# Pacing of the indirect row gathers on the Pool queue, and wider Vector instructions for the one-hot and dense-operand builds

A Trainium2 kernel in raw Bass, reviewed for correctness before it was run.

## The reference

~~~python
import numpy as np
import jax
import jax.numpy as jnp
def _softmax(x, axis=-1):
    return jax.nn.softmax(x, axis=axis)
def _gelu(x):
    return jax.nn.gelu(x, approximate=True)
def _silu(x):
    return jax.nn.silu(x)
def _sigmoid(x):
    return jax.nn.sigmoid(x)
def _layernorm(x, axis=-1, eps=1e-05):
    m = jnp.mean(x, axis=axis, keepdims=True)
    v = jnp.var(x, axis=axis, keepdims=True)
    return (x - m) / jnp.sqrt(v + eps)
def _scatter_add(tgt, idx, src, axis=0):
    return tgt.at[idx].add(src)
def _segment_sum(src, seg, n):
    return jax.ops.segment_sum(src, seg, n)
kernel_name = 'mk_gnn_preln_d4_gnn_r32_57c94d'
def setup_inputs(seed: int=0):
    np.random.seed(seed)
    _w = jnp.asarray
    def _rec_inputs():
        import jax
        import jax.numpy as jnp
        _gk = jax.random.key(seed)
        x = -0.000202 + 1 * jax.random.normal(jax.random.fold_in(_gk, 1), (3125, 64), jnp.float32)
        src = jax.random.randint(jax.random.fold_in(_gk, 2), (50000,), 0, 3125, jnp.int32)
        dst = jnp.minimum((3125 * jax.random.uniform(jax.random.fold_in(_gk, 3), (50000,)) ** 2.0).astype(jnp.int32), 99999)
        _o = jnp.argsort(dst, stable=True)
        src = src[_o]
        dst = dst[_o]
        edge_attr_16 = 0.000196303 + 1.00016 * jax.random.normal(jax.random.fold_in(_gk, 12), (50000, 16), jnp.float32)
        edge_attr_3 = 0.000669165 + 0.999965 * jax.random.normal(jax.random.fold_in(_gk, 13), (50000, 3), jnp.float32)
        edge_weight = jax.random.uniform(jax.random.fold_in(_gk, 15), (50000,), jnp.float32, 0.0, 1)
        return (x, src, dst, edge_attr_16, edge_attr_3, edge_weight)
    x, src, dst, edge_attr_16, edge_attr_3, edge_weight = _rec_inputs()
    def _L0_gnn_setup():
        import jax, jax.numpy as jnp
        import numpy as np
        N, E = (3125, 50000)
        IN_DIM, EMBED_DIM, EDGE_DIM = (64, 64, 16)
        EPS = 0.0
        key = jax.random.key(seed)
        ks = jax.random.split(key, 10)
        s = lambda fan_in: 1.0 / np.sqrt(fan_in)
        return {'x': jax.random.normal(ks[0], (N, IN_DIM), dtype=jnp.float32), 'edge_index': jax.random.randint(ks[1], (2, E), 0, N, dtype=jnp.int64), 'edge_attr': jax.random.normal(ks[2], (E, EDGE_DIM), dtype=jnp.float32), 'We': jax.random.uniform(ks[3], (EDGE_DIM, IN_DIM), jnp.float32, -s(EDGE_DIM), s(EDGE_DIM)), 'be': jax.random.uniform(ks[4], (IN_DIM,), jnp.float32, -s(EDGE_DIM), s(EDGE_DIM)), 'W1': jax.random.uniform(ks[5], (IN_DIM, EMBED_DIM), jnp.float32, -s(IN_DIM), s(IN_DIM)), 'b1': jax.random.uniform(ks[6], (EMBED_DIM,), jnp.float32, -s(IN_DIM), s(IN_DIM)), 'W2': jax.random.uniform(ks[7], (EMBED_DIM, EMBED_DIM), jnp.float32, -s(EMBED_DIM), s(EMBED_DIM)), 'b2': jax.random.uniform(ks[8], (EMBED_DIM,), jnp.float32, -s(EMBED_DIM), s(EMBED_DIM))}
    _L0_gnn_all = _L0_gnn_setup()
    _L0_gnn_in = {k: v for k, v in _L0_gnn_all.items() if k in ('We', 'be', 'W1', 'b1', 'W2', 'b2')}
    del _L0_gnn_all
    def _L1_gnn_setup():
        import jax, jax.numpy as jnp
        import numpy as np
        N = 3125
        E = 100000
        D = 64
        K = 10
        ALPHA = 0.1
        key = jax.random.key(seed)
        k1, k2, k3, k4 = jax.random.split(key, 4)
        feat = jax.random.normal(k1, (N, D), dtype=jnp.float32)
        src = jax.random.randint(k2, (E,), 0, N, dtype=jnp.int32)
        dst = jax.random.randint(k3, (E,), 0, N, dtype=jnp.int32)
        edge_weight = jax.random.uniform(k4, (E,), dtype=jnp.float32)
        return {'feat': feat, 'edge_weight': edge_weight, 'src': src, 'dst': dst}
    _L1_gnn_all = _L1_gnn_setup()
    _L1_gnn_in = {k: v for k, v in _L1_gnn_all.items() if k in ()}
    del _L1_gnn_all
    def _L2_gnn_setup():
        import jax, jax.numpy as jnp
        import numpy as np
        N, E = (50000, 25000)
        C, ED, L = (64, 3, 3)
        EPS = 1e-05
        def _layer_norm(h, g, b):
            mu = jnp.mean(h, axis=-1, keepdims=True)
            var = jnp.var(h, axis=-1, keepdims=True)
            return (h - mu) * jax.lax.rsqrt(var + EPS) * g + b
        key = jax.random.key(seed)
        ks = jax.random.split(key, 20)
        s = 0.1
        inp = {'x': jax.random.normal(ks[0], (N, C), dtype=jnp.float32), 'edge_index': jax.random.randint(ks[1], (2, E), 0, N, dtype=jnp.int64), 'edge_attr': jax.random.normal(ks[2], (E, ED), dtype=jnp.float32), 'W_node': jax.random.normal(ks[3], (L, C, C), dtype=jnp.float32) * s, 'W_e1': jax.random.normal(ks[4], (L, ED, C), dtype=jnp.float32) * s, 'b_e1': jnp.zeros((L, C), dtype=jnp.float32), 'W_e2': jax.random.normal(ks[5], (L, C, C), dtype=jnp.float32) * s, 'b_e2': jnp.zeros((L, C), dtype=jnp.float32), 'Wa1': jax.random.normal(ks[6], (L, 2 * C + ED, C), dtype=jnp.float32) * s, 'ba1': jnp.zeros((L, C), dtype=jnp.float32), 'Wa2': jax.random.normal(ks[7], (L, C, 1), dtype=jnp.float32) * s, 'ba2': jnp.zeros((L, 1), dtype=jnp.float32), 'bias': jnp.zeros((L, C), dtype=jnp.float32), 'ln_g': jnp.ones((L, C), dtype=jnp.float32), 'ln_b': jnp.zeros((L, C), dtype=jnp.float32)}
        return inp
    _L2_gnn_all = _L2_gnn_setup()
    _L2_gnn_in = {k: v for k, v in _L2_gnn_all.items() if k in ('W_node', 'W_e1', 'b_e1', 'W_e2', 'b_e2', 'Wa1', 'ba1', 'Wa2', 'ba2', 'bias', 'ln_g', 'ln_b')}
    del _L2_gnn_all
    def _L3_gnn_setup():
        import jax, jax.numpy as jnp
        import numpy as np
        N_NODES = 3125
        N_EDGES = 50000
        C_IN = 64
        C_OUT = 64
        BN_EPS = 1e-05
        key = jax.random.key(seed)
        k1, k2, k3, k4, k5 = jax.random.split(key, 5)
        x_bk_c = jax.random.normal(k1, (N_NODES, C_IN), dtype=jnp.float32)
        edge_index_batched = jax.random.randint(k2, (2, N_EDGES), 0, N_NODES, dtype=jnp.int64)
        W = jax.random.normal(k3, (C_OUT, 2 * C_IN), dtype=jnp.float32) / np.sqrt(2 * C_IN)
        bn_gamma = jnp.ones((C_OUT,), dtype=jnp.float32)
        bn_beta = jnp.zeros((C_OUT,), dtype=jnp.float32)
        bn_mean = 0.1 * jax.random.normal(k4, (C_OUT,), dtype=jnp.float32)
        bn_var = jnp.abs(1.0 + 0.1 * jax.random.normal(k5, (C_OUT,), dtype=jnp.float32))
        return {'x_bk_c': x_bk_c, 'edge_index_batched': edge_index_batched, 'W': W, 'bn_gamma': bn_gamma, 'bn_beta': bn_beta, 'bn_mean': bn_mean, 'bn_var': bn_var}
    _L3_gnn_all = _L3_gnn_setup()
    _L3_gnn_in = {k: v for k, v in _L3_gnn_all.items() if k in ('W', 'bn_gamma', 'bn_beta', 'bn_mean', 'bn_var')}
    del _L3_gnn_all
    return {'x': x, 'src': src, 'dst': dst, 'edge_attr_16': edge_attr_16, 'edge_attr_3': edge_attr_3, 'edge_weight': edge_weight, 'L0_gnn_We': _L0_gnn_in['We'], 'L0_gnn_be': _L0_gnn_in['be'], 'L0_gnn_W1': _L0_gnn_in['W1'], 'L0_gnn_b1': _L0_gnn_in['b1'], 'L0_gnn_W2': _L0_gnn_in['W2'], 'L0_gnn_b2': _L0_gnn_in['b2'], 'L2_gnn_W_node': _L2_gnn_in['W_node'], 'L2_gnn_W_e1': _L2_gnn_in['W_e1'], 'L2_gnn_b_e1': _L2_gnn_in['b_e1'], 'L2_gnn_W_e2': _L2_gnn_in['W_e2'], 'L2_gnn_b_e2': _L2_gnn_in['b_e2'], 'L2_gnn_Wa1': _L2_gnn_in['Wa1'], 'L2_gnn_ba1': _L2_gnn_in['ba1'], 'L2_gnn_Wa2': _L2_gnn_in['Wa2'], 'L2_gnn_ba2': _L2_gnn_in['ba2'], 'L2_gnn_bias': _L2_gnn_in['bias'], 'L2_gnn_ln_g': _L2_gnn_in['ln_g'], 'L2_gnn_ln_b': _L2_gnn_in['ln_b'], 'L3_gnn_W': _L3_gnn_in['W'], 'L3_gnn_bn_gamma': _L3_gnn_in['bn_gamma'], 'L3_gnn_bn_beta': _L3_gnn_in['bn_beta'], 'L3_gnn_bn_mean': _L3_gnn_in['bn_mean'], 'L3_gnn_bn_var': _L3_gnn_in['bn_var']}
def reference(x, src, dst, edge_attr_16, edge_attr_3, edge_weight, L0_gnn_We, L0_gnn_be, L0_gnn_W1, L0_gnn_b1, L0_gnn_W2, L0_gnn_b2, L2_gnn_W_node, L2_gnn_W_e1, L2_gnn_b_e1, L2_gnn_W_e2, L2_gnn_b_e2, L2_gnn_Wa1, L2_gnn_ba1, L2_gnn_Wa2, L2_gnn_ba2, L2_gnn_bias, L2_gnn_ln_g, L2_gnn_ln_b, L3_gnn_W, L3_gnn_bn_gamma, L3_gnn_bn_beta, L3_gnn_bn_mean, L3_gnn_bn_var):
    import jax
    import jax.numpy as jnp
    def _L0_gnn_ref(x, edge_index, edge_attr, We, be, W1, b1, W2, b2):
        import jax, jax.numpy as jnp
        import numpy as np
        N, E = (3125, 50000)
        IN_DIM, EMBED_DIM, EDGE_DIM = (64, 64, 16)
        EPS = 0.0
        src, dst = (edge_index[0], edge_index[1])
        e = edge_attr @ We + be
        msg = jax.nn.relu(x[src] + e)
        aggr = jax.ops.segment_sum(msg, dst, num_segments=x.shape[0])
        h = (1.0 + EPS) * x + aggr
        h = jax.nn.gelu(h @ W1 + b1, approximate=False)
        return h @ W2 + b2
    def _L1_gnn_ref(feat, edge_weight, src, dst):
        import jax, jax.numpy as jnp
        import numpy as np
        N = 3125
        E = 100000
        D = 64
        K = 10
        ALPHA = 0.1
        n = feat.shape[0]
        loop = jnp.arange(n, dtype=src.dtype)
        s = jnp.concatenate([src, loop])
        d = jnp.concatenate([dst, loop])
        w = jnp.concatenate([edge_weight, jnp.ones((n,), feat.dtype)])
        deg_out = jax.ops.segment_sum(w, s, num_segments=n)
        deg_in = jax.ops.segment_sum(w, d, num_segments=n)
        inv_sqrt_out = jnp.where(deg_out > 0, jax.lax.rsqrt(deg_out), 0.0)
        inv_sqrt_in = jnp.where(deg_in > 0, jax.lax.rsqrt(deg_in), 0.0)
        wn = w * inv_sqrt_out[s] * inv_sqrt_in[d]
        feat_0 = feat
        def step(h, _):
            agg = jax.ops.segment_sum(h[s] * wn[:, None], d, num_segments=n)
            return ((1.0 - ALPHA) * agg + ALPHA * feat_0, None)
        h, _ = jax.lax.scan(step, feat, None, length=K)
        return h
    def _L2_gnn_ref(x, edge_index, edge_attr, W_node, W_e1, b_e1, W_e2, b_e2, Wa1, ba1, Wa2, ba2, bias, ln_g, ln_b):
        import jax, jax.numpy as jnp
        import numpy as np
        N, E = (50000, 25000)
        C, ED, L = (64, 3, 3)
        EPS = 1e-05
        def _layer_norm(h, g, b):
            mu = jnp.mean(h, axis=-1, keepdims=True)
            var = jnp.var(h, axis=-1, keepdims=True)
            return (h - mu) * jax.lax.rsqrt(var + EPS) * g + b
        src = edge_index[0]
        dst = edge_index[1]
        n = x.shape[0]
        h = x
        for l in range(W_node.shape[0]):
            h_in = h
            hx = h @ W_node[l]
            ef = jax.nn.relu(edge_attr @ W_e1[l] + b_e1[l]) @ W_e2[l] + b_e2[l]
            xi = hx[dst]
            xj = hx[src]
            att_in = jnp.concatenate([xi, xj, edge_attr], axis=-1)
            a = jax.nn.sigmoid(jax.nn.relu(att_in @ Wa1[l] + ba1[l]) @ Wa2[l] + ba2[l])
            msg = a * (xj + ef)
            out = jax.ops.segment_sum(msg, dst, num_segments=n) + bias[l]
            out = _layer_norm(out, ln_g[l], ln_b[l])
            if l < W_node.shape[0] - 1:
                out = jax.nn.relu(out)
            h = out + h_in
        return h
    def _L3_gnn_ref(x_bk_c, edge_index_batched, W, bn_gamma, bn_beta, bn_mean, bn_var):
        import jax, jax.numpy as jnp
        import numpy as np
        N_NODES = 3125
        N_EDGES = 50000
        C_IN = 64
        C_OUT = 64
        BN_EPS = 1e-05
        row = edge_index_batched[0]
        col = edge_index_batched[1]
        x_i = x_bk_c[row]
        x_j = x_bk_c[col]
        e = jnp.concatenate((x_i, x_j - x_i), axis=1)
        h = jnp.einsum('ec,oc->eo', e, W)
        inv = bn_gamma * jax.lax.rsqrt(bn_var + BN_EPS)
        h = h * inv + (bn_beta - bn_mean * inv)
        h = h * jax.nn.sigmoid(h)
        x_out = jax.ops.segment_sum(h, row, num_segments=x_bk_c.shape[0])
        return x_out
    edge_index = jnp.stack([src, dst])
    h = jnp.maximum(_layernorm(x, axis=-1), 0.0)
    x = x + _L0_gnn_ref(h, edge_index, edge_attr_16, L0_gnn_We, L0_gnn_be, L0_gnn_W1, L0_gnn_b1, L0_gnn_W2, L0_gnn_b2)
    h = jnp.maximum(_layernorm(x, axis=-1), 0.0)
    x = x + _L1_gnn_ref(h, edge_weight, src, dst)
    h = jnp.maximum(_layernorm(x, axis=-1), 0.0)
    x = x + _L2_gnn_ref(h, edge_index, edge_attr_3, L2_gnn_W_node, L2_gnn_W_e1, L2_gnn_b_e1, L2_gnn_W_e2, L2_gnn_b_e2, L2_gnn_Wa1, L2_gnn_ba1, L2_gnn_Wa2, L2_gnn_ba2, L2_gnn_bias, L2_gnn_ln_g, L2_gnn_ln_b)
    h = jnp.maximum(_layernorm(x, axis=-1), 0.0)
    x = x + _L3_gnn_ref(h, edge_index, L3_gnn_W, L3_gnn_bn_gamma, L3_gnn_bn_beta, L3_gnn_bn_mean, L3_gnn_bn_var)
    return x
_drawn_inputs = setup_inputs
def setup_inputs(seed=0):
    import zlib
    import numpy as np
    out = dict(_drawn_inputs(seed))
    spreads = {'L2_gnn_b_e1': (0.0, 0.307),
     'L2_gnn_b_e2': (0.0, 0.1),
     'L2_gnn_ba1': (0.0, 0.8),
     'L2_gnn_ba2': (0.0, 0.8),
     'L2_gnn_bias': (0.0, 0.519),
     'L2_gnn_ln_g': (1.0, 0.2),
     'L2_gnn_ln_b': (0.0, 0.1),
     'L3_gnn_bn_gamma': (1.0, 0.2),
     'L3_gnn_bn_beta': (0.0, 0.1)}
    factors = {'edge_attr_3': 3.197,
     'edge_weight': 4.115,
     'L0_gnn_b1': 3.156,
     'L2_gnn_W_e1': 2.993,
     'L2_gnn_Wa1': 8.0,
     'L2_gnn_Wa2': 8.0}
    for name, (base, spread) in spreads.items():
        noise = np.random.default_rng([zlib.crc32(name.encode()), seed]).standard_normal(out[name].shape)
        drawn = base * np.exp(spread * noise) if base else spread * noise
        out[name] = jnp.asarray(drawn.astype(out[name].dtype))
    for name, factor in factors.items():
        out[name] = (out[name] * factor).astype(out[name].dtype)
    return out
~~~

## The kernel before

This version passed the check below.

Parts that the change does not touch are left out, as marked.

~~~python
from contextlib import ExitStack
import concourse.bass as bass
from concourse import mybir
F32 = mybir.dt.float32
BF16 = mybir.dt.bfloat16
F16 = mybir.dt.float16
I16 = mybir.dt.int16
I32 = mybir.dt.int32
ALU = mybir.AluOpType
ACT = mybir.ActivationFunctionType
AX_X = mybir.AxisListType.X
N, E, D = 3125, 50000, 64
LO, HI = 125, 25
EP, EJ = 125, 400
DA, DB = 16, 3
T = 416
K = 4
U = 8
CH = 4
UC = U // CH
CT = K * UC
BODY = K * U
NB = T // BODY
assert NB * BODY == T and T >= E // 128 + HI
R = 4
STEPS, ALPHA = 10, 0.1
LAYERS = 3
LN_EPS = 1e-5
C = 24
C_ATT3, C_ONE, C_W, C_KEY, C_OTHER = DA, DA + DB, DA + DB + 1, DA + DB + 2, DA + DB + 3
C2, C2_KEY, C2_OTHER = 4, 0, 1
SG = 8
G2 = EJ // SG // 2
ROUND = 12582912.0
CB = 4
CG = -(-HI // CB)
CW = CB * LO
BINS = HI * CG
PER2 = 11
PER_U = (5, 6)
PER_BODY = PER2 * U // 2
STEPS_D = NB * PER_BODY
TABLE_W = 576
assert STEPS_D >= T - 1 + BINS - HI and STEPS_D <= TABLE_W and HI - (CG - 1) * CB == 1
EV = 2
EO = 4
DB0 = 6
NR = 8
GROUPS = (3, 3, 3, 3, 2, 3)
NG = len(GROUPS)
GROUP_AT = [NR + sum(GROUPS[:g]) for g in range(NG)]
assert NR + sum(GROUPS) == HI and GROUPS[-1] * CW <= HI * D
LATE_G = min(g for g in range(NG) if GROUP_AT[g] + GROUPS[g] > (CG - 2) * CB)
TURN_BANK = (6, 7, 5)
assert NR <= (CG - 2) * CB
GR, GC, GP = 4, EJ // 4, 32
CHUNKS = [4] + [8] * 12
CHUNK_AT = [sum(CHUNKS[:c]) for c in range(len(CHUNKS))]
NC_ = len(CHUNKS)
CR = max(CHUNKS)
assert sum(CHUNKS) == GC and GR * CHUNKS[0] == 2 * SG and CR * GR == 2 * 2 * SG
JR = 8
EP_L0, EP_L2, EP_L3 = 0, 1, 1 + LAYERS
AB, AP, MW = 7, 68, 96
assert (AB - 1) * AP + MW <= 512 and 4 * AB >= HI and AP > D
ACC_LAST = (HI - 1) // AB * 512 + (HI - 1) % AB * AP
QB = 4
NQ = -(-HI // QB)
def gnn_kernel(nc, x, src, dst, edge_attr_16, edge_attr_3, edge_weight,
# ... lines 70 to 72 left out
    with ExitStack() as ctx:
        def sb(name, shape, dt=F32):
            return ctx.enter_context(nc.sbuf_tensor(name, shape, dt))
        def sem(name):
            return ctx.enter_context(nc.semaphore(name))
        rows_dst = nc.dram_tensor("rows_dst", [128 * T, C], F32).ap()
        rows_src = nc.dram_tensor("rows_src", [128 * T, C2], F32).ap()
        dense = nc.dram_tensor("dense", [CG, 128, HI, CW], F32).ap()
        table = nc.dram_tensor("table", [N, D], F32).ap()
        table2 = nc.dram_tensor("table2", [N, 2 * D], F32).ap()
        pair_rows = nc.dram_tensor("pair_rows", [GR, GC, EP], F16).ap()
        dst_rows = nc.dram_tensor("dst_rows", [GR, GC, EP], F16).ap()
        steps_of = nc.dram_tensor("steps_of", [3, BINS + 1], F32).ap()
        starts = nc.dram_tensor("starts", [2, HI], F32).ap()
# ... lines 87 to 150 left out
        WORDS = 35700
# ... lines 152 to 168 left out
        TABLES = 4 * TABLE_W + BINS + 1
        KEEP_FROM = WORDS - TABLES - HI * (CG * CB)
# ... lines 171 to 280 left out
        ps = ctx.enter_context(nc.psum_tensor("ps", [128, 8, 512], F32))
# ... lines 282 to 284 left out
        def projected_bank(q, side, width):
            return ps[0:LO, q % 3 * 2 + side, 0:QB // 2 * width].rearrange("p (j c) -> p j c", c=width)
        def projected(q, first, last, width):
            n = count_of(q)
            if n == 1:
                return ps[0:LO, q % 3 * 2, first:last].unsqueeze(1)
            return ps[0:LO, q % 3 * 2:q % 3 * 2 + 2, 0:QB // 2 * width].rearrange("p i (j c) -> p j i c", c=width)[:, :, :, first:last]
        def group_of(a, q, first=0, last=D):
            a = a[:, q * QB:q * QB + count_of(q), first:last]
            return a if count_of(q) == 1 else a.rearrange("p (j i) c -> p j i c", i=2)
# ... lines 295 to 308 left out
        FB = HI // AB
# ... lines 310 to 317 left out
        LT = 3 * D
# ... lines 319 to 443 left out
        LW = 9 + 4 * K
        def norm_loads(l):
            return [(biasr[:], bias2[l].partition_broadcast(LO)), (lngr[:], ln_g[l].partition_broadcast(LO)),
                    (lnbr[:], ln_b[l].partition_broadcast(LO))]
        def hold(eng, semaphore, value):
            eng.wait_ge(semaphore, value)
            eng.sem_inc(held, 1)
# ... lines 451 to 471 left out
        def over_units(ops, turn):
# ... lines 473 to 477 left out
            for u in range(U):
                turn(NB - 1, u, 2, u + 1 < U)
        def of(array, v):
            return array[:, v % R]
        block = ctx.enter_context(nc.Block())
        @block.sync
        def _(sp):
# ... lines 485 to 529 left out
            for x in range(3):
                sp.dma_start(steps_of[x:x + 1, 0:1], zero).then_inc(starts_out, 16)
            sp.dma_start(starts[0].unsqueeze(1), d_start[0:HI, :]).then_inc(starts_out, 16)
            sp.dma_start(starts[1].unsqueeze(0), start_of[0:1, :]).then_inc(starts_out, 16)
            sp.wait_ge(starts_out, 16 * 8)
            for h, (b0, n) in enumerate(((0, LO), (LO, BINS - LO))):
                for x, first in enumerate((1, 1, 1, 0, 0)):
                    sp.dma_start(bin_col[0:n, 2 * x + h:2 * x + h + 1],
                                 steps_of[(0, 1, 2, 1, 2)[x], first + b0:first + b0 + n].unsqueeze(1)).then_inc(starts_in, 16)
            for x in range(2):
                sp.dma_start(start_col[0:HI, x:x + 1], starts[x].unsqueeze(1)).then_inc(starts_in, 16)
            sp.dma_start(bin_end_f[:, 0:BINS - 1], steps_of[0:1, 2:BINS + 1]).then_inc(starts_in, 16)
            def write_projected(to, frm, ph):
# ... lines 543 to 551 left out
            def stream(ep, frm, to):
                view = frm.rearrange("(p t) c -> p t c", p=128)
                with sp.Fori(0, NB) as i:
                    m = ep * NB + i
                    for c in range(CH):
                        sp.wait_ge(slots_free, m * U + (c + 1) * UC)
                        sp.dma_start(to[:, c, :, :], view[:, bass.ds(i * BODY + c * CT, CT), :]).then_inc(pay_in[c], 16)
            table_sb = table.rearrange("(p h) d -> p h d", p=LO)
            table2_sb = table2.rearrange("(p h) d -> p h d", p=LO)
# ... lines 561 to 576 left out
            with sp.Fori(0, STEPS) as s:
                with sp.Fori(0, CG - 1) as c:
                    for g in range(NG):
                        sp.wait_ge(slot_used, (s * (CG - 1) + c) * NG + (g + 1))
                        if g == NG - 1:
                            sp.wait_ge(last_slot_free, 1)
                        sp.dma_start(slots[g], dense[bass.ds(c, 1), :, GROUP_AT[g]:GROUP_AT[g] + GROUPS[g], :].rearrange(
                            "o p b w -> (o p) b w")).then_inc(slot_in[g], 16)
            for l in range(LAYERS):
# ... lines 586 to 601 left out
        def _(pool):
# ... lines 603 to 611 left out
            nc.gpsimd.memset(bin_col[:], 0.0)
            pool.drain()
            pool.sem_inc(consts, 1)
            nc.gpsimd.memset(stage[:, :, :, 0:C_ONE], 0.0)
            nc.gpsimd.memset(stage[:, :, :, C_ONE:C_ONE + 1], 1.0)
# ... lines 617 to 627 left out
            nc.gpsimd.memset(fill2[:, :, C2_KEY + 1:C2], 0.0)
            pool.drain()
            pool.sem_inc(consts, 1)
            def scatter(n, to, copies, places, width, other=None):
                def prepare(i, h, wait):
                    js = bass.ds((i * 2 + h) * SG, SG)
                    if wait:
                        hold(pool, scattered[h], (i + n * G2) * (16 * SG))
                    for lo_c, hi_c, part in copies:
                        if hi_c is None and lo_c == other:
                            nc.gpsimd.tensor_copy(stage[:, h, :, lo_c].bitcast(I32), part[:, js])
                        elif hi_c is None:
                            nc.gpsimd.tensor_copy(stage[:, h, :, lo_c], part[:, js])
                        else:
                            nc.gpsimd.tensor_copy(stage[:, h, :, lo_c:hi_c], part[:, js, 0:hi_c - lo_c])
                    nc.gpsimd.tensor_copy(stage_at[:, h, :], places[:, js]).then_inc(staged, 1)
                def send(h, columns):
                    for j in columns:
                        nc.gpsimd.indirect_dma_start(
                            to, bass.IndirectOffsetOnAxis(ap=stage_at[:, h, j:j + 1], axis=0),
                            stage[:, h, j, 0:width], None).then_inc(scattered[h], 16)
                def two_groups(i, first, last):
                    for h in range(2):
                        hold(pool, staged, (i + n * G2) * 2 + (h + 1))
                        send(h, range(SG // 2))
                        if h == 0:
                            prepare(i, 1, not first)
                        elif not last:
                            prepare(i + 1, 0, True)
                        send(h, range(SG // 2, SG))
                prepare(0, 0, n > 0)
                two_groups(0, n == 0, False)
                with pool.Fori(1, G2 - 1) as i:
                    two_groups(i, False, False)
                two_groups(G2 - 1, False, True)
            def scatter_dst():
                for q in range(2 * G2):
                    h, j0 = q % 2, q * SG
                    pool.wait_ge(staged, q + 1)
                    pool.wait_ge(placed, next(c for c in range(NC_) if j0 + SG <= GR * (CHUNK_AT[c] + CHUNKS[c])) + 1)
                    for j in range(SG):
                        nc.gpsimd.indirect_dma_start(
                            rows_dst, bass.IndirectOffsetOnAxis(ap=pos_dst[:, j0 + j:j0 + j + 1], axis=0),
                            stage[:, h, j, :], None).then_inc(scattered[h], 16)
            def gather(ep, p, c_other, frm, width):
                hold(pool, table_in, 32 * (NQ * ep + 1))
                with pool.Fori(0, NB) as i:
                    m = ep * NB + i
                    for c in range(CH):
                        pool.wait_ge(pay_in[c], 16 * (m + 1))
                        hold(pool, slots_free, m * U + (c + 1) * UC)
                        for u in range(c * U // CH, (c + 1) * U // CH):
                            for k in range(K):
                                j = (u * K + k) % CT
                                nc.gpsimd.indirect_dma_start(
                                    rows[:, u, k, 0:width], None, frm,
                                    bass.IndirectOffsetOnAxis(ap=p[:, c, j, c_other:c_other + 1].bitcast(I32), axis=0)).then_inc(gathered[u], 16)
            pool.wait_ge(filled, 16 * 8)
            scatter_dst()
            gather(EP_L0, pay, C_OTHER, table, D)
            pool.wait_ge(src_filled, 16 * 4)
            pool.wait_ge(made_rows, 1)
            pool.wait_ge(placed, 2 * NC_)
            scatter(1, rows_src, [(C2_KEY, None, lo_src[:]), (C2_OTHER, None, dst_f[:])], pos_src[:], C2, C2_OTHER)
            for l in range(LAYERS):
                gather(l + EP_L2, pay, C_OTHER, table2, 2 * D)
            gather(EP_L3, pay2, C2_OTHER, table, D)
        @block.vector
        def _(v):
            done = [0]
            def link(ins):
                done[0] += 1
                ins.then_inc(dve_step, 1)
                v.wait_ge(dve_step, done[0])
            def steps(loop, count, index):
                start, n = done[0], [0]
                def link_in(ins):
                    n[0] += 1
                    ins.then_inc(dve_step, 1)
                    v.wait_ge(dve_step, index * count + (start + n[0]))
                return link_in
            def over_d(a):
                return a.unsqueeze(2).to_broadcast([LO, HI, D])
            def over_hi(a):
                return a.unsqueeze(1).to_broadcast([LO, HI, D])
            sqrts = [0]
            def layer_norm(link, frm, to, tmp, n):
                link(nc.vector.tensor_reduce(mean[:], frm, AX_X, ALU.add))
                link(nc.vector.tensor_scalar(mean[:], mean[:], 1.0 / D, None, ALU.mult))
                link(nc.vector.tensor_tensor(to, frm, over_d(mean[:]), ALU.subtract))
                link(nc.vector.tensor_tensor(tmp, to, to, ALU.mult))
                link(nc.vector.tensor_reduce(var[:], tmp, AX_X, ALU.add))
                nc.vector.tensor_scalar(var[:], var[:], 1.0 / D, LN_EPS, ALU.mult, ALU.add).then_inc(sqrt_in, 1)
                v.wait_ge(sqrt_out, n + 1)
                link(nc.vector.reciprocal(rstd[:], rstd[:]))
                link(nc.vector.tensor_tensor(to, to, over_d(rstd[:]), ALU.mult))
            LN_LINKS = 7
            v.sem_inc(proj_read, 1)
            v.sem_inc(layer_w_free, 1)
# ... lines 727 to 730 left out
            nc.vector.memset(zeros_b[:], 0.0)
            nc.vector.tensor_copy(iota_row_b[:], iota_row[:])
            nc.vector.tensor_copy(iota_col_h[:], iota_t[:, 0:CW])
            nc.vector.tensor_scalar(ident_b[:], iota_row[:], iota_p[:, 0:1], None, ALU.is_equal)
            nc.vector.tensor_scalar(tri, iota_row[0:EP, 0:EP], iota_p[0:EP, 0:1], None, ALU.is_lt)
            link(nc.vector.tensor_scalar(ident[:], iota_row[:], iota_p[:, 0:1], None, ALU.is_equal))
            v.sem_inc(dve_consts, 1)
            v.wait_ge(loaded0, 16 * 2)
# ... lines 739 to 747 left out
            for q in range(4):
                js = slice(q * GC, (q + 1) * GC)
                if q >= 2:
                    v.wait_ge(counted, (GC * (q - 1) + 20 * GR - 1) // (20 * GR))
                nc.vector.tensor_tensor(dst_one[:, q % 2], hib[:, 1, js].unsqueeze(2).to_broadcast([EP, GC, GP]),
                                        iota_row_b[0:EP, 0:GP].unsqueeze(1).to_broadcast([EP, GC, GP]), ALU.is_equal)
                nc.vector.tensor_tensor(src_one[:, js, :], hib[:, 0, js].unsqueeze(2).to_broadcast([EP, GC, HI]),
                                        iota_row_b[0:EP, 0:HI].unsqueeze(1).to_broadcast([EP, GC, HI]),
                                        ALU.is_equal).then_inc(ones_made, 1)
            link(nc.vector.tensor_scalar(g_of[:], iota_p[:], 1.0 / GP, -(0.5 - 0.5 / GP), ALU.mult, ALU.add))
            link(nc.vector.tensor_scalar(g_of[:], g_of[:], ROUND, None, ALU.add))
            link(nc.vector.tensor_scalar(g_of[:], g_of[:], -ROUND, None, ALU.add))
            link(nc.vector.scalar_tensor_tensor(p32[:], g_of[:], -float(GP), iota_p[:], ALU.mult, ALU.add))
            nc.vector.tensor_scalar(same_d, iota_d, p32[:, 0:1], None, ALU.is_equal)
            link(nc.vector.tensor_scalar(d_before, iota_d[0:HI, :], p32[0:HI, 0:1], None, ALU.is_gt))
            link(nc.vector.scalar_tensor_tensor(earlier_g, iota_g, g_of[:, 0:1], same_d, ALU.is_gt, ALU.mult))
            done_tiles = [0]
            def compare(upto):
                for j in range(done_tiles[0], upto):
                    r, g = divmod(j, GR)
                    c = next(x for x in range(NC_) if r < CHUNK_AT[x] + CHUNKS[x])
                    if r == CHUNK_AT[c] and g == 0:
                        v.wait_ge(pair_loaded[c % 2], 16 * (c // 2 + 1))
                    if j % (JR // 2) == 0 and j >= JR:
                        v.wait_ge(compared, j - JR // 2)
                    at = (r - CHUNK_AT[c]) * EP
                    nc.vector.scalar_tensor_tensor(junk[:, j % JR, :], pair_in[:, c % 2, g, at:at + EP], pair[:, j:j + 1], tri,
                                                   ALU.is_equal, ALU.mult, accum_out=in_tile[:, j:j + 1]).then_inc(compared, 1)
                done_tiles[0] = max(done_tiles[0], upto)
            def whole_tiles(to, count):
# ... lines 778 to 782 left out
            flat_earlier = earlier.rearrange("p s r -> p (s r)")
            link(nc.vector.tensor_tensor_scan(flat_earlier, ones_b[:, 0:1].to_broadcast([128, HI * (GC + 1)]), flat_earlier, 0.0,
                                              ALU.mult, ALU.add))
            nc.vector.tensor_tensor(here, earlier[:, :, GC], earlier[:, :, 0], ALU.subtract).then_inc(here_ready, 1)
# ... lines 787 to 803 left out
            def look_up(m):
# ... lines 805 to 809 left out
                nc.vector.tensor_scalar(dst_oneT[:, m % 2, 0:n * EP], dst_in[:, m % 2, 0:n * EP], p32[:, 0:1], None,
                                        ALU.is_equal).then_inc(oneT_ready, 1)
                nc.vector.tensor_tensor(looked[:, m % 2, :, 0:n], earlier[:, :, r0:r0 + n],
                                        base[:, m // NC_, :].unsqueeze(2).to_broadcast([128, HI, n]), ALU.add).then_inc(looked_ready, 1)
            def place(order, to):
                look_up(order * NC_)
# ... lines 816 to 858 left out
            link(nc.vector.tensor_tensor(bnr[:, 1, :], bnr[:, 1, :], bnr[:, 2, :], ALU.subtract))
            link(nc.vector.tensor_tensor(w3d[:, 0], w3s[:, 0:D].unsqueeze(1).to_broadcast([D, 2, D]),
                                         w3s[:, D:2 * D].unsqueeze(1).to_broadcast([D, 2, D]), ALU.subtract))
            link(nc.vector.tensor_scalar(w3d[:, 0], w3d[:, 0], bnc[:, 0:1], None, ALU.mult))
            nc.vector.tensor_scalar(w3d[:, 1], w3s[:, D:2 * D].unsqueeze(1).to_broadcast([D, 2, D]), bnc[:, 0:1], None,
                                    ALU.mult).then_inc(w3_ready, 1)
            v.wait_ge(w3_turned, 1)
# ... lines 866 to 900 left out
            link(nc.vector.tensor_scalar(turn_of, turn_of, -ROUND, None, ALU.add))
            link(nc.vector.scalar_tensor_tensor(turn_of, turn_of, -float(EV), bin_of, ALU.mult, ALU.add))
            link(nc.vector.tensor_scalar(bank_of, turn_of, 512.0, float(DB0 * 512), ALU.mult, ALU.add))
            link(nc.vector.tensor_scalar(need, bin_of, 1.0, None, ALU.add))
            for x, to, most in ((1, tile_of, T - 1), (2, key_of, CG * T - 1)):
                link(nc.vector.tensor_tensor(turn_of.rearrange(two, b=2), step_sums(x), iota_t[0:1, :].rearrange(two, b=2), ALU.add))
                link(nc.vector.tensor_scalar(to, turn_of, float(most), None, ALU.min))
            for x in range(2):
                ins = nc.vector.tensor_scalar(begun[0:HI, x, 0:T], iota_t[0:HI, 0:T], start_col[0:HI, x:x + 1], None, ALU.is_ge)
            ins.then_inc(starts_ready, 1)
            v.wait_ge(starts_summed, 2)
            for side, bank in ((1, 5), (0, 6)):
                block_of, bank_no = bin_of[:, 0:T], turn_of[:, 0:T]
                link(nc.vector.tensor_scalar(block_of, ps[0:1, bank, 0:T], -1.0, None, ALU.add))
                link(nc.vector.tensor_scalar(tab_at[:, side, :], block_of, float(3 * D), None, ALU.mult))
                link(nc.vector.tensor_scalar(bank_no, block_of, 1.0 / AB, -(0.5 - 0.5 / AB), ALU.mult, ALU.add))
                link(nc.vector.tensor_scalar(bank_no, bank_no, ROUND, None, ALU.add))
                link(nc.vector.tensor_scalar(bank_no, bank_no, -ROUND, float(512 - AB * AP), ALU.add, ALU.mult))
                link(nc.vector.scalar_tensor_tensor(acc_at[:, side, :], block_of, float(AP), bank_no, ALU.mult, ALU.add))
            link(nc.vector.tensor_scalar(bin_end[:, 0:BINS - 1], bin_end_f[:, 0:BINS - 1], float(PER2), None, ALU.add))
            link(nc.vector.memset(bin_end[:, BINS - 1:BINS], STEPS_D + PER2))
            v.sem_inc(blk_ready, 1)
            src_bits = all_rows[:, :, C_OTHER].bitcast(I32)
            v.wait_ge(all_in, 16 * 4)
            nc.vector.tensor_copy(w_left[:, 0, :], all_rows[:, :, C_W])
            link(nc.vector.tensor_copy(src_all, src_bits))
            link(nc.vector.tensor_scalar(lo_col, src_all, 1.0 / HI, -0.48, ALU.mult, ALU.add))
            link(nc.vector.tensor_scalar(lo_col, lo_col, ROUND, None, ALU.add))
            link(nc.vector.tensor_scalar(lo_col, lo_col, -ROUND, None, ALU.add))
            link(nc.vector.scalar_tensor_tensor(src_blk, lo_col, -float(HI), src_all, ALU.mult, ALU.add))
            link(nc.vector.scalar_tensor_tensor(src_blk, src_blk, float(LO), all_rows[:, :, C_KEY], ALU.mult, ALU.add))
            for g in range(CG):
                nc.vector.tensor_scalar(rel_key[:, g, :], src_blk, float(-g * CW), None, ALU.add)
            for part in range(3):
                link(nc.vector.tensor_copy(w_parts[:, :, part], w_left[:, part, :]))
                if part < 2:
                    link(nc.vector.tensor_tensor(w_left[:, part + 1, :], w_left[:, part, :], w_parts[:, :, part], ALU.subtract))
            flat_keys = rel_key.rearrange("p g t -> p (g t)")
            operand_at, fetch_operands = fours(v, {"tile": (tile_of, 0, T - 1), "key": (key_of, 0, CG * T - 1)})
            def dense_operands(i, u):
                first = first_step(u)
                for k in range(PER_U[u % 2]):
                    slot = (first + k) % PER2
                    tile_at, key_at = operand_at["tile", first + k], operand_at["key", first + k]
                    v.wait_ge(built, i * PER_BODY + (first + k + 1))
                    if (first + k) % 2:
                        nc.vector.scalar_tensor_tensor(
                            lhs[:, slot], iota_row_b[:].unsqueeze(1).to_broadcast([128, 3, 128]), lo_col[:, bass.ds(tile_at, 1)],
                            w_parts[:, bass.ds(tile_at, 1), :].rearrange("p o c -> p (o c)").unsqueeze(2).to_broadcast([128, 3, 128]),
                            ALU.is_equal, ALU.mult)
                    else:
                        for part in range(3):
                            nc.vector.tensor_scalar(lhs[:, slot, part, :], iota_row_b[:], lo_col[:, bass.ds(tile_at, 1)],
                                                    w_left[:, part, bass.ds(tile_at, 1)], ALU.is_equal, ALU.mult)
                    nc.vector.tensor_scalar(rhs[:, slot, :], iota_col_h[:], flat_keys[:, bass.ds(key_at, 1)], None,
                                            ALU.is_equal).then_inc(op_ready, 1)
            def one_hots(m, v_, p, c_key, weights, turned):
                c = v_ % U // UC
                if v_ % UC == 0:
                    v.wait_ge(pay_in[c], 16 * (m + (v_ // U + 1)))
                v.wait_ge(slots_free, m * U + (v_ + U - R + 1))
                j0 = v_ * K % CT
                if weights:
                    nc.vector.tensor_copy(of(msg, v_)[:, :, D], p[:, c, j0:j0 + K, C_W])
                for k in range(K):
                    key_at = p[:, c, j0 + k, c_key:c_key + 1]
                    if turned:
                        nc.vector.tensor_scalar(of(ohb, v_)[:, k, :], iota_row_b[:], key_at, None, ALU.is_equal)
                    ins = nc.vector.tensor_scalar(of(oh, v_)[:, k, :], iota_row_b[:], key_at, None, ALU.is_equal)
                ins.then_inc(oh_ready, 1)
            def by_two(a):
                return a.rearrange("p (q k) d -> p q k d", q=2)
            def add_local_rows(m, v_, n1, edge):
                v.wait_ge(lin_ready, m * U + (v_ + 1))
                v.wait_ge(gathered[v_ % U], 16 * K * (m + 1))
                to, at_ = (1, D) if edge else (0, 0)
                sums = by_two(of(s1, v_)[:, to])
                nc.vector.tensor_tensor(sums, local_ps[:, :, :, 0], by_two(rows[:, v_ % U, :, at_:at_ + D]), ALU.add).then_inc(add_a, 1)
                if edge:
                    nc.vector.tensor_tensor(by_two(of(s1, v_)[:, 0]), edge_ps, by_two(rows[:, v_ % U, :, 0:D]), ALU.add)
                v.wait_ge(add_a, n1 + 1)
                nc.vector.tensor_tensor(sums, sums, local_ps[:, :, :, 1], ALU.add).then_inc(add_b, 1)
                v.wait_ge(add_b, n1 + 1)
                nc.vector.tensor_tensor(sums, sums, local_ps[:, :, :, 2], ALU.add).then_inc(sum_ready, 1)
            v.wait_ge(pay_in[0], 16)
            link(nc.vector.memset(msg, 0.0))
            def turn_keys(i, v_):
                v.wait_ge(tr_ready, i * U + (v_ + 1))
                nc.vector.tensor_copy(of(payT, v_), payT0(v_)).then_inc(payT_ready, 1)
            def turn0(i, u, before, more):
                if u == 0:
                    fetch_operands(i, u)
                if before == 0:
                    one_hots(i, u, pay, C_KEY, True, False)
                    turn_keys(i, u)
                if more:
                    one_hots(i, u + 1, pay, C_KEY, True, False)
                dense_operands(i, u)
                if u + 1 < U:
                    fetch_operands(i, u + 1)
                if more:
                    turn_keys(i, u + 1)
                v.wait_ge(lin_ready, i * U + (u + 1))
                nc.vector.tensor_scalar(of(msg, u)[:, :, 0:D], lin(u), 0.0, None, ALU.max).then_inc(msg_ready, 1)
            over_units(v, turn0)
            v.sem_inc(sum_ready, NB * U)
            v.wait_ge(acc_done, 1)
            v.wait_ge(bank_free, EV + BINS)
            nc.vector.tensor_reduce(deg[:, 0, :], deg_parts[0:LO].rearrange("p d s -> p s d")[:, 0:HI, :], AX_X, ALU.add)
            nc.vector.tensor_copy(deg[:, 1, 0:FB * AB].rearrange("p (g b) -> p g b", g=FB), acc_full[:, :, :, D])
            nc.vector.tensor_copy(deg[:, 1, FB * AB:HI], acc_rest[:, :, D])
            nc.vector.tensor_tensor(in_full(hs), in_full(hs), acc_full[:, :, :, 0:D], ALU.add)
            nc.vector.tensor_tensor(in_rest(hs), in_rest(hs), acc_rest[:, :, 0:D], ALU.add).then_inc(acc_read, 1)
# ... lines 1014 to 1047 left out
            start = done[0]
            def next_h(n, bank, first, count, h, h_next):
                bl = bass.ds(first, count)
                sums = ps[0:LO, bank, 0:count * 2 * D].rearrange("p (k c) -> p k c", k=count)
                v.wait_ge(turned, n + 3)
                nc.vector.tensor_tensor(t2[:, bl, :], h[:, bl, :], sums[:, :, 0:D], ALU.add).then_inc(dve_step, 1)
                v.wait_ge(dve_step, n * 2 + (start + 1))
                nc.vector.tensor_tensor(t2[:, bl, :], t2[:, bl, :], sums[:, :, D:2 * D], ALU.add).then_inc(turned_read, 1)
                v.wait_ge(turned_read, n + 2)
                nc.vector.tensor_tensor(kept_sums[:, 0:count, :], t2[:, bl, :], keep[:, bl].unsqueeze(2).to_broadcast([LO, count, D]),
                                        ALU.mult).then_inc(dve_step, 1)
                v.wait_ge(dve_step, n * 2 + (start + 2))
# ... lines 1060 to 1073 left out
            COUNT = 9 + LN_LINKS
            for l in range(LAYERS):
# ... lines 1076 to 1081 left out
                v.wait_ge(layer_w, 16 * LW * (l + 1))
                lk(nc.vector.tensor_copy(floor[:], floors[:, bass.ds(l, 1)]))
                v.sem_inc(hs_ready, 1)
                hold(v, table_in, 32 * (NQ * l + 1))
                for q in range(NQ):
                    v.wait_ge(proj_done, groups_before(l + 1) + (q + 2))
# ... lines 1088 to 1102 left out
                def turn2(i, u, before, more):
# ... lines 1104 to 1115 left out
                    v.wait_ge(zr_ready, n1 + 1)
                    nc.vector.tensor_reduce(of(logit, u), of(zr, u), AX_X, ALU.add).then_inc(logit_ready, 1)
                over_units(v, turn2)
                message((l + EP_L2) * NB + (NB - 1), U - 1, l * (NB * U) + (NB * U - 1))
# ... lines 1120 to 1123 left out
                nc.vector.tensor_tensor(in_rest(t1), acc_rest[:, :, 0:D],
                                        biasr[:].unsqueeze(1).to_broadcast([LO, HI - FB * AB, D]), ALU.add).then_inc(acc_read, 1)
                v.wait_ge(acc_read, l + EP_L2 + 1)
                layer_norm(lk, t1[:], t2[:], t1[:], l + 4)
# ... lines 1128 to 1161 left out
        def _(a):
# ... lines 1163 to 1199 left out
            def evict(d, c, at_col, q, g, end):
                blocks = CB if g < CG - 1 else 1
                slot, bank = q % EO, DB0 + q % EV
                b = d * CG + g
                a.wait_ge(ev_out[slot], c * (16 * CB * CG // EO) + 16 * (q // EO + 1))
                hold(a, built, end)
                for r in range(blocks):
# ... lines 1207 to 1211 left out
                to = dense[bass.ds(c, 1), :, g * CB:g * CB + blocks, at_col:at_col + LO].rearrange("o p b w -> (o p) b w")
                a.dma_start(to, ev[:, slot, 0:blocks * LO].rearrange("p (b w) -> p b w", b=blocks)).then_inc(ev_out[slot], 16)
            def ends_of(d):
                return load_counts(a, bin_end[0:1, bass.ds(d * CG, CG)], PER2 + 1, PER2 + STEPS_D)
# ... lines 1216 to 1224 left out
            def payload(m, v_, bank):
                a.wait_ge(slots_free, m * U + (v_ + U - R + 1))
                a.wait_ge(tr_ready, m * U + (v_ + 1))
                nc.scalar.copy(of(payT, v_), payT_ps(bank)).then_inc(payT_ready, 1)
            def take_turned(ph):
                for q in range(NQ):
# ... lines 1231 to 1247 left out
            def take(n, to, frm):
                a.wait_ge(turned, n + 1)
                nc.scalar.copy(to, frm).then_inc(oT_ready, 1)
            with a.Fori(0, STEPS) as s:
# ... lines 1252 to 1258 left out
            for l in range(LAYERS):
# ... lines 1260 to 1266 left out
                def turn2(i, u, before, more):
                    m = (l + EP_L2) * NB + i
                    def prepare(v_):
                        payload(m, v_, 6)
                        n1 = (l * NB + i) * U + v_
                        a.wait_ge(hid_done, n1 + 1)
                        nc.scalar.activation(of(hid, v_), hid_ps, ACT.Relu).then_inc(hid_ready, 1)
                        a.wait_ge(ohT_done, n1 + 1)
                        nc.scalar.copy(of(ohT, v_), ohT_ps).then_inc(ohT_ready, 1)
                    if before == 0:
                        prepare(u)
# ... lines 1278 to 1280 left out
                    a.wait_ge(logit_ready, n1 + 1)
                    nc.scalar.activation(of(att, u), of(logit, u), ACT.Sigmoid, bias=ba2c[:, 0:1]).then_inc(att_ready, 1)
                over_units(a, turn2)
                root(rstd[:], var[:], l + 4)
# ... lines 1285 to 1287 left out
            def turn3(i, u, before, more):
                m = i + EP_L3 * NB
                def prepare(v_):
                    a.wait_ge(slots_free, m * U + (v_ + U - R + 1))
                    a.wait_ge(ohT_done, (i + LAYERS * NB) * U + (v_ + 1))
                    nc.scalar.copy(of(ohT, v_), ohT_ps).then_inc(ohT_ready, 1)
                if before == 0:
                    prepare(u)
                if more:
                    prepare(u + 1)
                a.wait_ge(sum_ready, m * U + (u + 1))
                nc.scalar.activation(of(msg, u)[:, :, 0:D], of(s1, u)[:, 0], ACT.Silu).then_inc(msg_ready, 1)
            over_units(a, turn3)
        @block.tensor
        def _(pe):
# ... lines 1303 to 1362 left out
            def dense_steps(i, u):
# ... lines 1364 to 1366 left out
                for k in range(PER_U[u % 2]):
                    slot = (first + k) % PER2
                    pe.reg_alu(at_least_one, step_at["need", first + k], 1, ALU.max)
                    hold(pe, bank_free, at_least_one)
                    pe.wait_ge(op_ready, i * PER_BODY + (first + k + 1))
                    for part in range(3):
                        ins = mm(flat[:, bass.ds(step_at["bank", first + k], CW)], lhs[:, slot, part, :], rhs[:, slot, :], start=False, stop=False)
# ... lines 1374 to 1392 left out
            def sum_up(i, m, v_, side):
                offs = load_unit(acc_at, side, i, v_, ACC_LAST)
                pe.wait_ge(oh_ready, m * U + (v_ + 1))
                pe.wait_ge(msg_ready, m * U + (v_ + 1))
                for k in range(K):
# ... lines 1398 to 1400 left out
            def turn0(i, u, before, more):
# ... lines 1402 to 1408 left out
                mm(ps[:, 4 + u % 2, 0:K * D], of(payT, u), wl0[:].rearrange("p k d -> p (k d)"))
                pe.wait_ge(gathered[u], 16 * K * (i + 1))
                mm(lin(u), ident[:], rows[:, u, :, 0:D], start=False).then_inc(lin_ready, 1)
                if before == 2:
# ... lines 1413 to 1452 left out
            pe.wait_ge(kept_in, 16 * CG)
            def times(bank, h, b, bin_, width, half, first, last):
                return mm(ps[half * D:(half + 1) * D, bank, 0:width], h[:, b, :], bin_, start=first, stop=last)
            def turn(n, bank, frm, count):
                pe.wait_ge(oT_ready, n + 1)
                pe.wait_ge(turned_read, n)
                for k in range(count):
                    ins = nc.tensor.transpose(ps[0:LO, bank, k * 128:(k + 1) * 128], frm[:, k * LO:(k + 1) * LO], ident[:])
                ins.then_inc(turned, 1)
            for s in range(STEPS):
                h = (hs, hs2)[s % 2]
# ... lines 1464 to 1500 left out
            def turn_one_hots(m, v_):
                pe.wait_ge(oh_ready, m * U + (v_ + 1))
                for k in range(K):
                    ins = nc.tensor.transpose(ohT_ps[:, k, :], of(ohb, v_)[:, k, :], ident_b[:])
# ... lines 1505 to 1574 left out
_INS = ['x', 'src', 'dst', 'edge_attr_16', 'edge_attr_3', 'edge_weight',
# ... lines 1576 to 1579 left out
_OUTS = [((N, D), 'float32')]
def kernel(**inputs):
# ... lines 1582 to 1587 left out
    for name in _INS:
        a = _np.ascontiguousarray(inputs[name])
        arrays[f"in_{name}_dram"] = a
        args.append(nc.dram_tensor(f"in_{name}_dram", a.shape, _mybir.dt.from_np(a.dtype), kind="ExternalInput").ap())
    for i, (shape, dtype) in enumerate(_OUTS):
        dt = _mybir.dt.from_np(_np.dtype(dtype))
        args.append(nc.dram_tensor(f"out_{i}_dram", shape, dt, kind="ExternalOutput").ap())
# ... lines 1595 to 1599 left out
~~~

## The change

The change limits how many indirect gathers the Pool engine keeps in flight. Before every second gather of unit `u` it waits on the completion count of unit `u - 1`. It also cuts the number of Vector instructions. The three-part weighted one-hot `lhs` always comes from one `scalar_tensor_tensor`, and layer 0's K one-hots come from one broadcast `tensor_tensor` instead of K `tensor_scalar` instructions.

~~~diff
--- before.py
+++ after.py
@@ -677,8 +677,10 @@
                         pool.wait_ge(pay_in[c], 16 * (m + 1))
                         hold(pool, slots_free, m * U + (c + 1) * UC)
                         for u in range(c * U // CH, (c + 1) * U // CH):
                             for k in range(K):
+                                if u and k % 2 == 0:
+                                    hold(pool, gathered[u - 1], 16 * (K * m + (k + 2)))
                                 j = (u * K + k) % CT
                                 nc.gpsimd.indirect_dma_start(
                                     rows[:, u, k, 0:width], None, frm,
                                     bass.IndirectOffsetOnAxis(ap=p[:, c, j, c_other:c_other + 1].bitcast(I32), axis=0)).then_inc(gathered[u], 16)
@@ -942,17 +944,12 @@
                 for k in range(PER_U[u % 2]):
                     slot = (first + k) % PER2
                     tile_at, key_at = operand_at["tile", first + k], operand_at["key", first + k]
                     v.wait_ge(built, i * PER_BODY + (first + k + 1))
-                    if (first + k) % 2:
-                        nc.vector.scalar_tensor_tensor(
-                            lhs[:, slot], iota_row_b[:].unsqueeze(1).to_broadcast([128, 3, 128]), lo_col[:, bass.ds(tile_at, 1)],
-                            w_parts[:, bass.ds(tile_at, 1), :].rearrange("p o c -> p (o c)").unsqueeze(2).to_broadcast([128, 3, 128]),
-                            ALU.is_equal, ALU.mult)
-                    else:
-                        for part in range(3):
-                            nc.vector.tensor_scalar(lhs[:, slot, part, :], iota_row_b[:], lo_col[:, bass.ds(tile_at, 1)],
-                                                    w_left[:, part, bass.ds(tile_at, 1)], ALU.is_equal, ALU.mult)
+                    nc.vector.scalar_tensor_tensor(
+                        lhs[:, slot], iota_row_b[:].unsqueeze(1).to_broadcast([128, 3, 128]), lo_col[:, bass.ds(tile_at, 1)],
+                        w_parts[:, bass.ds(tile_at, 1), :].rearrange("p o c -> p (o c)").unsqueeze(2).to_broadcast([128, 3, 128]),
+                        ALU.is_equal, ALU.mult)
                     nc.vector.tensor_scalar(rhs[:, slot, :], iota_col_h[:], flat_keys[:, bass.ds(key_at, 1)], None,
                                             ALU.is_equal).then_inc(op_ready, 1)
             def one_hots(m, v_, p, c_key, weights, turned):
                 c = v_ % U // UC
@@ -961,12 +958,16 @@
                 v.wait_ge(slots_free, m * U + (v_ + U - R + 1))
                 j0 = v_ * K % CT
                 if weights:
                     nc.vector.tensor_copy(of(msg, v_)[:, :, D], p[:, c, j0:j0 + K, C_W])
+                if not turned:
+                    nc.vector.tensor_tensor(of(oh, v_), iota_row_b[:].unsqueeze(1).to_broadcast([128, K, 128]),
+                                            p[:, c, j0:j0 + K, c_key].unsqueeze(2).to_broadcast([128, K, 128]),
+                                            ALU.is_equal).then_inc(oh_ready, 1)
+                    return
                 for k in range(K):
                     key_at = p[:, c, j0 + k, c_key:c_key + 1]
-                    if turned:
-                        nc.vector.tensor_scalar(of(ohb, v_)[:, k, :], iota_row_b[:], key_at, None, ALU.is_equal)
+                    nc.vector.tensor_scalar(of(ohb, v_)[:, k, :], iota_row_b[:], key_at, None, ALU.is_equal)
                     ins = nc.vector.tensor_scalar(of(oh, v_)[:, k, :], iota_row_b[:], key_at, None, ALU.is_equal)
                 ins.then_inc(oh_ready, 1)
             def by_two(a):
                 return a.rearrange("p (q k) d -> p q k d", q=2)
~~~

## The check

The check is the build for the chip, then a run in the instruction-level simulator with its race detector on. The run must end, and the outputs must be finite and agree with the reference within bounds. The ways it can end:

A. it passes
B. a data race: two accesses to the same memory (SBUF, PSUM or DRAM) that nothing orders, a PSUM bank conflict among them
C. a semaphore race: a wait that different increments can meet, or an increment or clear that is not ordered with a wait and can change what the wait sees
D. deadlock or hang: instructions wait on each other for ever, whether the build finds the cycle, the simulator stops, or the run times out
E. NaN or inf turns up in an output or on the way
F. wrong values: finite, but they differ from the reference by more than the check allows
G. a read of memory that was never written or still holds another tile's data, or an access out of bounds
H. the build refuses the kernel: no space, an operand or instruction that the hardware rules do not allow, or a check of the builder such as low-precision accumulation
I. the chip stops the program with an error

## The review, before the run

**Gather pacing: progress.** The new line is `hold(pool, gathered[u - 1], 16 * (K * m + (k + 2)))`, with K = 4 and k in {0, 2}.
- Each trip adds 16 × 4 to each `gathered[u]`. The epochs are numbered 0 to 4 without gaps, so the count before trip m is 64m.
- The waits ask for 64m + 32 and 64m + 64. All four gathers of `u - 1` were issued earlier in the same trip, so both values are reachable.
- No gather needs a later Pool instruction to finish. `if u` skips unit 0, so there is no index -1. No deadlock is visible.
- `held` gains 7 × 2 × 13 × 5 = 910 increments, and no visible line waits on it. `gathered` already reaches 64 × 65 = 4160, so the size of the count is not new.

**Gather pacing: which increments meet the wait.** This is the place that deserves the least trust.
- At k = 0 all four gathers of `u - 1` may be in flight, each adding 16 to the same semaphore. The wait asks for two of the four.
- Nothing orders their completions, so gathers 0 and 1, gathers 2 and 3, or a mix of partial engine counts can reach 64m + 32.
- The Trainium skill's "DMA: Bandwidth & Descriptors" says that DMAs sharing a semaphore can fill each other's counts, that a shared queue does not order completion, and that each in-flight slot should have its own semaphore.
- The wait at k = 2 asks for 64m + 64, which is everything issued, so only one set of increments can meet it.
- The visible older DMA waits use complete counts, for example `16 * K * (m + 1)` on `gathered` and `(i + n * G2) * (16 * SG)` on `scattered[h]`. Per-slot semaphores such as `pay_in[c]`, `slot_in[g]` and `ev_out[slot]` keep that discipline.
- No data rests on the new partial wait. Reuse of `rows` is still guarded by `slots_free`, and the readers wait for the full `gathered` count. Values are safe either way. The question is whether the detector accepts an ambiguous wait or treats one Pool queue as completing in order.

**`dense_operands`.**
- The removed branch multiplied by the `w_left` parts. The kept branch uses `w_parts`, copied from those same parts, with the remainder formed by `w_left - w_parts`. Assuming `lhs` has the dtype of `w_parts`, the products are equal: one part value where the index matches, zero elsewhere.
- The kept form already ran at odd steps with the same registers and shapes.
- Every copy into `w_parts` goes through `link` before the loop, so it is written and visible.
- The wait on `built` before slot reuse is unchanged, and `op_ready` still gets one increment per step from the following `rhs` write. Safe.

**`one_hots`.**
- The visible callers with `turned` False are the layer 0 calls. `p[:, c, j0:j0 + K, c_key]` is [128, 4]; CT = 8, so j0 is 0 or 4 and stays inside. Broadcasting gives [128, 4, 128], matching `of(oh, v_)`.
- Inputs of different dtypes in `tensor_tensor` appear to have a precedent in `w_left - w_parts`. The row numbers 0 to 127 are exact in bf16 and the compare is fp32, so the result is the same.
- The early return still gives exactly one `oh_ready` increment per call. The waits on `pay_in[c]` and `slots_free` and the weight copy come before it.
- `ohb` is not written in this branch, and it was not before.
- Both SBUF inputs start at partition 0, so the quadrant hazard does not arise. Nothing new touches PSUM.

**Build.** The new wait values are affine in the loop index, like `m * U + ...`, and add two distinct values to the Pool loop. All broadcast forms already occur. No refusal is expected.

Chances: A 0.39, B 0.03, C 0.51, D 0.02, E 0.01, F 0.01, G 0.01, H 0.02, I 0.00.

Forecast: C

## The result

The version failed with a semaphore race.

~~~text
SemaphoreRace: Pool (I-2166) waits for semaphore $132 gathered0 >= 32, which can be met by Pool (I-2149) (incremented it to 16), Pool (I-2152) (incremented it to 32) and also by Pool (I-2155) (incremented it to 48), Pool (I-2158) (incremented it to 64): on hardware the wait may pass after either.
~~~

## The repair

A later version passed the same check. Against the failing version:

~~~diff
--- before.py
+++ after.py
@@ -672,20 +672,20 @@
             def gather(ep, p, c_other, frm, width):
                 hold(pool, table_in, 32 * (NQ * ep + 1))
                 with pool.Fori(0, NB) as i:
                     m = ep * NB + i
                     for c in range(CH):
                         pool.wait_ge(pay_in[c], 16 * (m + 1))
                         hold(pool, slots_free, m * U + (c + 1) * UC)
                         for u in range(c * U // CH, (c + 1) * U // CH):
                             for k in range(K):
-                                if u and k % 2 == 0:
-                                    hold(pool, gathered[u - 1], 16 * (K * m + (k + 2)))
+                                if u and k == 2:
+                                    hold(pool, gathered[u - 1], 16 * K * (m + 1))
                                 j = (u * K + k) % CT
                                 nc.gpsimd.indirect_dma_start(
                                     rows[:, u, k, 0:width], None, frm,
                                     bass.IndirectOffsetOnAxis(ap=p[:, c, j, c_other:c_other + 1].bitcast(I32), axis=0)).then_inc(gathered[u], 16)
             pool.wait_ge(filled, 16 * 8)
             scatter_dst()
             gather(EP_L0, pay, C_OTHER, table, D)
             pool.wait_ge(src_filled, 16 * 4)
             pool.wait_ge(made_rows, 1)
~~~

## Why

The fault is in the two lines added to `gather`:

`if u and k % 2 == 0:`
`hold(pool, gathered[u - 1], 16 * (K * m + (k + 2)))`

With K = 4 the condition is true at k = 0 and k = 2. Unit `u - 1` has already issued its four gathers of this trip, and each adds 16 to `gathered[u - 1]`. The semaphore goes from 64m to 64m + 64.

- At k = 0 the wait asks for 64m + 32, half of what may be in flight.
- At k = 2 the wait asks for 64m + 64, all of it.

The message names `gathered0 >= 32`. The semaphore gives u = 1. The value gives 4m + k + 2 = 2, so m = 0 and k = 0. This is the first new wait that the Pool engine reaches, in the first trip of the layer 0 gather.

Four gathers of unit 0 may be outstanding there. The tool lists them by their running counts of 16, 32, 48 and 64. In issue order the first two would meet the wait. Nothing orders the completions, so the last two could supply the same 32. That is the message: the wait "can be met by" one pair "and also by" the other. The same shape recurs for u = 1 to 7 in every trip of every gather.

The repair is one condition and one value:

`if u and k == 2:`
`hold(pool, gathered[u - 1], 16 * K * (m + 1))`

The condition is the cure, because it removes the k = 0 wait. The new expression changes nothing at k = 2: 16 × (4m + 4) and 16 × 4 × (m + 1) are both 64(m + 1). That total is reached only when all four gathers of `u - 1` are complete, so only one set of increments can meet it.

This does more than quiet the checker, since the ambiguous wait is gone and the pacing wait that is left means that all four gathers of `u - 1` are complete. No data ordering is lost. `slots_free` still guards reuse of `rows`, and the readers shown still wait for `16 * K * (m + 1)` on their own unit.

The price is looser pacing. At k = 0 and k = 1 of unit `u`, the four gathers of `u - 1` may still be open. Counting the gathers of one trip alone, that allows up to six in flight, where the failing version aimed at about four.

The Vector edits in `dense_operands` and `one_hots` have nothing to do with the failure. The repair leaves them alone, and the repaired version passed with them.

Two things are not settled. Nothing shown says what the pacing gains or which limit it serves. A separate semaphore for each pair of gathers would probably keep the tighter pacing, but that is not run.

## On a chip

The ambiguity is real on a chip: the Trainium skill's "DMA: Bandwidth & Descriptors" says that in-flight DMAs sharing a semaphore can fill each other's counts and that completion is not ordered by queue. By the code shown, the early wait protects no data, so the likely effect is only that the Pool engine proceeds after a different mix of completions, with the same results. No chip run is shown.

## The review in hindsight

The review was right. The deciding step was to set the wait value against the number of gathers in flight: "At k = 0 all four gathers of `u - 1` may be in flight, each adding 16 to the same semaphore. The wait asks for two of the four." The tool message says the same with numbers. The review also cleared the k = 2 wait correctly; the repair keeps that wait at the same value and passes.

It left one question open, whether the checker "treats one Pool queue as completing in order", and that kept 0.39 on a pass. The skill page it cited already denies such ordering, so the chance of C could have been higher.

Its remark that "The visible older DMA waits use complete counts" was broader than the printed code could prove. The wait on `table_in` for `32 * (NQ * ep + 1)` is visible, but its increments are in lines left out. The forecast did not depend on this.

## What to carry to other kernels

When a change adds a wait on a DMA completion semaphore, count the DMAs that may be in flight on that semaphore at that moment. If the wait asks for some but not all of them, different completions can meet it, even when one engine issued them all on one queue. Wait for the full count, or give each group that must be told apart its own semaphore and wait for that group's full count. This holds for waits meant only as pacing too: the checker rejected this one although, by the code shown, no data depended on it.
